# A change to a kernel

A Trainium2 kernel in raw Bass for eight cores. Each change is traced through the code before it is run; then its result is given, and at the end why.

## The inputs

The reference program's inputs, by name, type and shape, before any split over the cores:

~~~text
x: float32 [8, 128, 512]
ctx_4096: float32 [8, 128, 512]
mask_BxSxS2_bk0: bool [8, 128, 128]
L0_attn_q_codes: int32 [512, 4096]
L0_attn_q_scales: float32 [4, 4096]
L0_attn_k_codes: int32 [512, 1024]
L0_attn_k_scales: float32 [4, 1024]
L0_attn_v_codes: int32 [512, 1024]
L0_attn_v_scales: float32 [4, 1024]
L0_attn_o_codes: int32 [4096, 512]
L0_attn_o_scales: float32 [32, 512]
L0_xattn_position_bias: float32 [32, 128, 128]
L0_xattn_ln_weight: float32 [512]
L0_xattn_w_q: float32 [4096, 512]
L0_xattn_w_k: float32 [4096, 512]
L0_xattn_w_v: float32 [4096, 512]
L0_xattn_w_out: float32 [512, 4096]
L0_ffn_gate_w: float32 [8, 512]
L0_ffn_lora_A: float32 [8, 64, 512]
L0_ffn_lora_B: float32 [8, 512, 64]
L1_attn_Wq: float32 [512, 512]
L1_attn_Wk: float32 [512, 128]
L1_attn_Wv: float32 [512, 128]
L1_attn_Wo: float32 [512, 512]
L1_xattn_Wq: float32 [512, 4096]
L1_xattn_bq: float32 [4096]
L1_xattn_Wkv: float32 [512, 2048]
L1_xattn_bkv: float32 [2048]
L1_xattn_Wo: float32 [4096, 512]
L1_xattn_bo: float32 [512]
L1_ffn_weight: float32 [512, 512]
L1_ffn_bias: float32 [512]
L1_ffn_lora_A: float32 [3, 16, 512]
L1_ffn_lora_B: float32 [3, 512, 16]
L1_ffn_lora_start_indices: int32 [4]
~~~

## The kernel

This version passes the check below. Parts that the changes do not touch are left out, as marked.

~~~python
from contextlib import ExitStack
import numpy as np
import concourse.bass as bass
from concourse import mybir
F32 = mybir.dt.float32
F32R = mybir.dt.float32r
I32 = mybir.dt.int32
U8 = mybir.dt.uint8
ALU = mybir.AluOpType
ACT = mybir.ActivationFunctionType
AX = mybir.AxisListType
CORES = 8
S = 128
D = 512
KT = D // 128
NH, HD = 32, 128
G = 4
STEPS = NH // G
NKV = 8
HW1 = D // NH
E, RANK = 8, 64
ADAPTERS, AR = 3, 16
EPS = 1e-5
MASKED = -1e30
HI, LO = 0, 1
TILE = 512
BLOCK = KT * TILE
RAW_SLOTS = 5
SPLIT_SLOTS = 5
NARROW_LAG = 3
BCAST_AHEAD = 3
SELFATT, CROSS0, NARROW, CROSS1 = 0, 1, 2, 3
NORM_OF = {SELFATT: 0, CROSS0: 1, "moe": 2, NARROW: 3, CROSS1: 4, "ffn": 5}
LATE_KV = {0: "k", 1: "v"}
# ... lines 35 to 54 left out
def block_order():
    def steps(layer):
        return [block for s in range(STEPS + 2) for block in step_blocks(layer, s)]
    return ([(SELFATT, "k", 0), (SELFATT, "v", 0)] + steps(SELFATT) + [(CROSS0, "k", 1)] + steps(CROSS0)
            + [("moe", "a", 0), (CROSS1, "k", 1), ("moe", "b", 0), (NARROW, "q", 0), (CROSS1, "v", 0), (NARROW, "o", 0)]
            + steps(CROSS1) + [("ffn", "w", 0)])
ORDER = block_order()
BLOCKS = len(ORDER)
NUMBER = {block: n for n, block in enumerate(ORDER)}
CODE_NUMBER = {}
for _n, _block in enumerate(ORDER):
    if _block[0] == SELFATT:
        CODE_NUMBER[_n] = len(CODE_NUMBER)
CODE_BLOCKS = list(CODE_NUMBER)
CODE_END = max(CODE_NUMBER) + 1
SCALE_ROWS = 64
assert len(CODE_NUMBER) * KT <= 2 * SCALE_ROWS
EARLY_ROWS = [9, 13, 19, 6 * KT]
CODE_ROWS = KT * len(CODE_NUMBER)
def rows_until(n):
    if n + 1 < len(EARLY_ROWS):
        return EARLY_ROWS[n + 1]
    return KT * len([m for m in CODE_NUMBER if m <= n + BCAST_AHEAD])
def pool_tiles(n):
    if n in CODE_NUMBER:
        return 0
    return 1 if ORDER[n][0] == CROSS0 else 2
POOL_TILES = [(n, t) for n in range(BLOCKS) for t in range(pool_tiles(n))]
POOL_LOW_BEFORE = [sum(pool_tiles(m) for m in range(n)) for n in range(BLOCKS + 1)]
def vector_parts(n):
    half = KT // 2
    return [(max(pool_tiles(n), half * h), half * (h + 1)) for h in range(2)
            if n not in CODE_NUMBER and pool_tiles(n) < half * (h + 1)]
DVE_LOW_BEFORE = [sum(len(vector_parts(m)) for m in range(n)) for n in range(BLOCKS + 1)]
SPLIT_BEFORE = [sum(m not in CODE_NUMBER for m in range(n)) for n in range(BLOCKS + 1)]
def as_f32(ap):
    return ap.bitcast(F32)
def nothing(*_):
    pass
def product(pe, out, stationary, moving, first, last, each=nothing, between=nothing):
    for kt in range(KT):
        each(HI, kt)
        for part in (HI, LO):
            pe.matmul(out, stationary(HI, kt), moving(part, kt), start=first and kt == 0 and part == HI, stop=False,
                      skip_group_check=True)
    between()
    for kt in range(KT):
        each(LO, kt)
        done = pe.matmul(out, stationary(LO, kt), moving(HI, kt), start=False, stop=last and kt == KT - 1,
                         skip_group_check=True)
    return done
def product_f32(pe, out, stationary, moving, first, last, each=nothing, between=nothing):
    for kt in range(KT):
        each(kt)
        if kt == KT // 2:
            between()
        done = pe.matmul(out, stationary(kt), moving(kt), start=first and kt == 0, stop=last and kt == KT - 1,
                         skip_group_check=True)
    return done
def heads4(ap):
    return ap.rearrange("p (h k) -> p h k", h=G)
def split_end(task):
    n = NUMBER[task]
    end = n + BCAST_AHEAD + 1
    beyond = SPLIT_SLOTS - BCAST_AHEAD
    return min(end + min(max(end + 1 - CODE_END, 0) // 2, beyond), BLOCKS)
class WeightStream:
    def __init__(self, nc, ctx, dram):
        self.dram = dram
        self.raw = ctx.enter_context(nc.sbuf_tensor("weights_raw", [128, RAW_SLOTS, BLOCK], F32))
        self.split = ctx.enter_context(nc.sbuf_tensor("weights_split", [128, SPLIT_SLOTS, 2, BLOCK], F32R))
        self.loaded = [[ctx.enter_context(nc.semaphore(f"block_loaded{i}_{half}")) for half in range(2)]
                       for i in range(RAW_SLOTS)]
        def sem(name):
            return ctx.enter_context(nc.semaphore(name))
        self.dequantized = sem("tile_dequantized")
        self.high_done = sem("half_block_high")
        self.pool_low = sem("tile_low_gpsimd")
        self.dve_low = sem("block_low_vector")
        self.used = sem("block_used")
        self.next = {"load": 0, "high": 0, "pool": 0, "dve": 0}
    def _take(self, who, end):
        first = self.next[who]
        self.next[who] = max(first, end)
        return range(first, end)
    def raw_tiles(self, n, a, z):
        return self.raw[:, n % RAW_SLOTS, a * TILE:z * TILE]
    def split_tiles(self, n, part, a, z):
        return self.split[:, n % SPLIT_SLOTS, part, a * TILE:z * TILE]
    def wait_loaded(self, eng, n, half):
        eng.wait_ge(self.loaded[n % RAW_SLOTS][half], 16 * (n // RAW_SLOTS + 1))
    def load(self, sp, end):
        for n in self._take("load", end):
            layer, kind, i = ORDER[n]
            for half in range(2):
                a, z = KT // 2 * half, KT // 2 * (half + 1)
                old = n - RAW_SLOTS
                if old in CODE_NUMBER:
                    sp.wait_ge(self.used, old + 1)
                elif old >= 0:
                    if pool_tiles(old) > a:
                        sp.wait_ge(self.pool_low, POOL_LOW_BEFORE[old] + min(pool_tiles(old), z))
                    if pool_tiles(old) < z:
                        sp.wait_ge(self.dve_low, self.vector_done(old, half))
                to = self.raw_tiles(n, a, z)
                if n in CODE_NUMBER:
                    to = to.bitcast(I32)
                sp.dma_start(to, self.dram[layer, kind][i, :, a * TILE:z * TILE]).then_inc(self.loaded[n % RAW_SLOTS][half], 16)
    def high(self, act, end, hold=0):
        half = KT // 2
        for unit in self._take("high", 2 * end - hold):
            n, h = unit // 2, unit % 2
            if n in CODE_NUMBER:
                continue
            if h == 0:
                if n >= SPLIT_SLOTS:
                    act.wait_ge(self.used, n - SPLIT_SLOTS + 1)
            self.wait_loaded(act, n, h)
            act.activation(self.split_tiles(n, HI, half * h, half * (h + 1)),
                           self.raw_tiles(n, half * h, half * (h + 1)), ACT.Copy).then_inc(self.high_done, 1)
    def low_gpsimd(self, pool, end, hold=0):
        for unit in self._take("pool", POOL_LOW_BEFORE[end] - hold):
            n, t = POOL_TILES[unit]
            pool.wait_ge(self.high_done, 2 * SPLIT_BEFORE[n] + 1 + t // 2)
            pool.tensor_tensor(self.split_tiles(n, LO, t, t + 1), self.raw_tiles(n, t, t + 1),
                               as_f32(self.split_tiles(n, HI, t, t + 1)), ALU.subtract).then_inc(self.pool_low, 1)
    def low_vector(self, dve, end):
        for n in self._take("dve", end):
            for a, z in vector_parts(n):
                dve.wait_ge(self.high_done, 2 * SPLIT_BEFORE[n] + z // 2)
                dve.tensor_tensor(self.split_tiles(n, LO, a, z), self.raw_tiles(n, a, z),
                                  as_f32(self.split_tiles(n, HI, a, z)), ALU.subtract).then_inc(self.dve_low, 1)
    def vector_done(self, n, half):
        return DVE_LOW_BEFORE[n + 1] - (half == 0 and len(vector_parts(n)) == 2)
    def wait_half_ready(self, pe, n, half):
        a, z = KT // 2 * half, KT // 2 * (half + 1)
        if pool_tiles(n) > a:
            pe.wait_ge(self.pool_low, POOL_LOW_BEFORE[n] + min(pool_tiles(n), z))
        if pool_tiles(n) < z:
            pe.wait_ge(self.dve_low, self.vector_done(n, half))
    def wait_ready(self, pe, n):
        for half in range(2):
            self.wait_half_ready(pe, n, half)
    def wait_dequantized(self, pe, n, t):
        pe.wait_ge(self.dequantized, KT * CODE_NUMBER[n] + t + 1)
    def tile(self, n, t, part):
        return self.split_tiles(n, part, t, t + 1)
def decoder(nc, a, out):
    with ExitStack() as ctx:
        def sb(name, shape, dt=F32):
            return ctx.enter_context(nc.sbuf_tensor(name, shape, dt))
        def sem(name):
            return ctx.enter_context(nc.semaphore(name))
        stream = WeightStream(nc, ctx, a["blocks"])
        used = stream.used
        x = sb("x_stream", [128, D])
        ident = sb("ident", [128, 128])
        centered = sb("centered", [128, D])
        xT = sb("xT", [128, 2, KT, S], F32R)
        stats, mean_var = sb("stats", [128, 6]), sb("mean_var", [128, 2])
        minus_half = sb("minus_half", [128, 1])
        row_sum, neg_mean, sum_squares, var_eps, radicand, factor, rstd, std = (sb(n, [128, 1]) for n in (
            "row_sum", "neg_mean", "sum_squares", "var_eps", "radicand", "factor", "rstd", "std"))
        contextT = sb("contextT", [128, 2, KT, S], F32R)
        q_tok, k_tok = sb("q_tok", [128, TILE]), sb("k_tok", [128, TILE])
        qT, kT_step = sb("qT", [128, G, S]), sb("kT_step", [128, G, S])
        v_step = sb("v_step", [128, 2, TILE])
        xT_whole, outT_whole = v_step[:, 0].rearrange("p (k t) -> p k t", k=KT), v_step[:, 1]
        kT_all, v_all = sb("kT_all", [128, NKV, S]), sb("v_all", [128, NKV * HD])
        masked_scores = sb("masked_scores", [128, TILE])
        neg_max = sb("neg_max", [128, 3, G])
        exp_sum, inv_sum = (sb(n, [128, 2, G]) for n in ("exp_sum", "inv_sum"))
        exp_sums, inv_sums = (sb(n, [128, NH]) for n in ("exp_sums", "inv_sums"))
        probs = sb("probs", [128, 2, TILE])
        probsT = sb("probsT", [128, TILE])
        outT = sb("outT", [128, 2, TILE], F32R)
        direct, crossed = sb("direct", [128, TILE]), sb("crossed", [128, TILE])
        scales = sb("scales", [128, 2, TILE], F32R)
        row_choice = sb("row_choice", [128, 64], F32R)
        cos0, sin0 = sb("cos0", [128, 2, HD]), sb("sin0", [128, 2, HD])
# ... lines 235 to 267 left out
        banks = {n: ctx.enter_context(nc.psum_tensor(n, [128, TILE], F32)) for n in (
            "y_bank", "proj0_bank", "proj1_bank", "turn0_bank", "turn1_bank", "score_bank", "probsT_bank", "outT_bank")}
        y_bank, proj0, proj1, turn0, turn1, score0, probsT_bank, outT_bank = (b[:] for b in banks.values())
        early_rows = rows_until(NUMBER[SELFATT, "q", 1] - 1)
        def bcast_bank(r):
            free = (proj1, turn1, outT_bank, probsT_bank) if r < early_rows else (proj1, turn1)
            return free[r % len(free)]
        def bcast_before(r):
            same = [old + 1 for old in range(r) if bcast_bank(old) is bcast_bank(r)]
            return same[-1] if same else 0
        norm_banks = (turn0, score0)
        gate = probsT_bank[:, 0:E]
        def slot(layer, s):
            return s % (3 if layer == NARROW else 2)
        TAILS = ((CROSS0, STEPS - 1), (CROSS1, STEPS - 1))
        HALVES = ((0, range(G // 2)), (1, range(G // 2, G)))
        def parts(layer, s):
            return HALVES if (layer, s) in TAILS else ((1, range(G)),)
        def query_parts(layer, s):
            return HALVES if (layer, s) == (CROSS1, 0) else ((1, range(G)),)
        def cols_of(heads):
            return slice(heads.start * S, heads.stop * S)
        def is_second_half(layer, s, part):
            return (layer, s) in TAILS and part == 1
        def probs_slot(layer, s):
            return (probs[:, 0], probs[:, 1], masked_scores[:])[slot(layer, s)]
        def turned_probs(layer, s, part=1):
            if layer == NARROW and s % 2:
                return y_bank, q_tok[:]
            return turn0 if is_second_half(layer, s, part) else probsT_bank, probsT[:]
        def score_bank(layer, s, part=1):
            if layer == NARROW:
                return (score0, turn1, proj0)[slot(layer, s)]
            return turn1 if is_second_half(layer, s, part) else score0
        def query_bank(layer, s, part=1):
            return turn1 if part == 1 and len(query_parts(layer, s)) > 1 else turn0
        def attend_bank(layer, s, part=1):
            return score0 if is_second_half(layer, s, part) else outT_bank
        x_loaded, ident_loaded, context_loaded = sem("x_loaded"), sem("ident_loaded"), sem("context_loaded")
# ... lines 307 to 329 left out
        outT_high, outT_ready = sem("outT_high"), sem("outT_ready")
# ... lines 331 to 339 left out
        def reader(task):
            layer, kind, _ = task
            if layer in (SELFATT, NARROW):
                return "act" if kind == "v" else "dve"
            return "dve" if kind == "v" else "act"
        def bank_of(task):
            layer, kind, i = task
            if layer == NARROW or layer == SELFATT and kind == "q":
                return proj0
            if layer == SELFATT:
                return score0 if (kind, i) == ("v", 0) else y_bank
            if layer == CROSS0:
                return (proj0, proj1)[[t for t in tasks if t[0] == CROSS0].index(task) % 2]
            return proj1 if kind in "kv" and task != (CROSS1, "v", 1) else (proj0, proj1)[i % 2 if kind == "q" else 0]
# ... lines 354 to 357 left out
        def wait_read(eng, task):
            eng.wait_ge(act_read if reader(task) == "act" else dve_read, read_count[task])
        def bank_before(task):
            before = [t for t in tasks[:tasks.index(task)] if t[0] == task[0] and bank_of(t) is bank_of(task)]
            return before[-1] if before else None
        def at(layer, s, part=1):
            return STEPS * layer + s + 1 + sum(tail < (layer, s) for tail in TAILS) + is_second_half(layer, s, part)
        first_of_norm = {(SELFATT, "k", 0), (CROSS0, "q", 0), (NARROW, "q", 0), (CROSS1, "q", 0)}
        def q_turns(layer, s, part=1):
            if layer <= CROSS0:
                return STEPS * layer + s + 1
            return 2 * STEPS + 1 + (s + 1 + part if layer == CROSS1 and s == 0 else s + 2 if layer == CROSS1 else 0)
        def outs(layer, s=0, part=1):
            if layer == "moe":
                return at(CROSS0, STEPS - 1) + 1
            if layer == NARROW:
                return outs("moe") + 1
            return at(layer, s, part) - (STEPS - 2) * (layer == CROSS1)
        def lows(layer, s=0, part=1):
            return outs(layer, s, part) - STEPS
        def at_wide(layer, s, part=1):
            return at(layer, s, part) - STEPS * (layer > NARROW)
        def inversions(layer, s, part=1):
            padded = 0 if layer == SELFATT else at(*((layer, s, part) if layer == CROSS0 else TAILS[0])) - STEPS
            return at_wide(layer, s, part) + padded
        K_TURNS = {}
        for task in tasks:
            if task[1] == "k":
                K_TURNS[task] = len(K_TURNS) + 1
        NARROW_K_TURN = len(K_TURNS) + 1
        ROTATIONS = {}
        for task in [t for t in tasks if t[0] == SELFATT and t[1] in "kq"] + [(NARROW, "q", 0)]:
# ... lines 390 to 395 left out
        def _(sp):
            def load(end):
                stream.load(sp, end)
            sp.dma_start(ident[:], a["ident"]).then_inc(ident_loaded, 16)
# ... lines 400 to 402 left out
            for to, name in ((cos0, "cos0"), (sin0, "sin0")):
                sp.dma_start(to[:], a[name]).then_inc(rope_loaded, 16)
            load(RAW_SLOTS)
            sp.dma_start(causal_raw[:], a["causal"]).then_inc(causal_loaded, 16)
# ... lines 407 to 409 left out
            for to, name in tables:
                sp.dma_start(to[:], a[name]).then_inc(tables_loaded, 16)
            load(2 * RAW_SLOTS + 1)
            for to, name in rows:
                sp.dma_start(to[:], a[name].partition_broadcast(128)).then_inc(rows_loaded, 16)
            sp.dma_start(masked_scores[:], a["contextT"]).then_inc(context_loaded, 16)
            sp.dma_start(small_raw[:], a["small"]).then_inc(small_loaded, 16)
# ... lines 417 to 431 left out
        def _(pe):
            def broadcast_row(r):
                if r % SCALE_ROWS == 0:
                    pe.wait_ge(choice_ready, 1)
                    pe.wait_ge(scales_ready, r // SCALE_ROWS + 1)
                if bcast_before(r) > 0:
                    pe.wait_ge(stream.dequantized, bcast_before(r))
                row = r % SCALE_ROWS
                pe.matmul(bcast_bank(r), row_choice[:, row:row + 1].broadcast_to([128, 128]),
                          scales[:, r // SCALE_ROWS, :], start=True, stop=True).then_inc(bcast_done, 1)
            def turn(bank, tok, last_inc, heads=range(G)):
                for h in heads:
                    last = pe.transpose(bank[:, h * 128:(h + 1) * 128], tok[:, h * 128:(h + 1) * 128], ident[:])
                last.then_inc(last_inc, 1)
            def broadcast_between(n, kt):
                if n < CODE_END:
                    first, end = rows_until(n - 1), rows_until(n)
                    for r in range(first + (end - first) * kt // 4, first + (end - first) * (kt + 1) // 4):
                        broadcast_row(r)
            def stay_busy(products):
                for _ in range(products):
                    pe.matmul(proj0, identR[:], causal4[:].rearrange("p h k -> p (h k)"), start=True, stop=True)
# ... lines 454 to 466 left out
            def wait_input(number, kt):
                if kt % 2 == 0:
                    pe.wait_ge(xT_high, 2 * number + kt // 2 + 1)
            def wait_input_low(number):
                pe.wait_ge(xT_ready, 2 * number)
            def project(task, between=nothing):
# ... lines 473 to 478 left out
                if layer == SELFATT:
                    def each_code(kt):
                        broadcast_between(n, kt)
                        if fresh:
                            wait_input(NORM_OF[layer], kt)
                        stream.wait_dequantized(pe, n, kt)
                    product_f32(pe, bank_of(task), lambda kt: xT_whole[:, kt, :], lambda kt: stream.raw_tiles(n, kt, kt + 1),
                                True, True, each_code, between).then_inc(used, 1)
                    return
                if task == (CROSS0, "k", 0):
                    pe.wait_ge(context_ready, 1)
                if task == (CROSS0, "v", 0):
                    pe.wait_ge(stream.dequantized, KT * len(CODE_NUMBER))
                src = contextT if kind in "kv" and layer in (CROSS0, CROSS1) else xT
                def each(part, kt):
                    if part == HI:
                        broadcast_between(n, kt)
                    if part == HI and kt % 2 == 0:
                        stream.wait_half_ready(pe, n, kt // 2)
                    if fresh and part == HI:
                        wait_input(NORM_OF[layer], kt)
                def before_low():
                    if fresh:
                        wait_input_low(NORM_OF[layer])
                    between()
                product(pe, bank_of(task), lambda p, kt: src[:, p, kt, :], lambda p, kt: stream.tile(n, kt, p),
                        True, True, each, before_low).then_inc(used, 1)
            def output(layer, s, between):
                n = NUMBER[layer, "o", s]
                if layer == SELFATT and s == 0:
                    wait_read(pe, (SELFATT, "v", 1))
                if layer == SELFATT:
                    def each_code(h):
                        broadcast_between(n, h)
                        if h == 0:
                            pe.wait_ge(outT_high, outs(layer, s))
                        stream.wait_dequantized(pe, n, h)
                    product_f32(pe, y_bank, lambda h: outT_whole[:, h * 128:(h + 1) * 128],
                                lambda h: stream.raw_tiles(n, h, h + 1), s == 0, s == STEPS - 1, each_code, between)\
                        .then_inc(used, 1)
                    return
                def each(part, h):
                    if part == HI and h % 2 == 0:
                        stream.wait_half_ready(pe, n, h // 2)
                    for half, heads in parts(layer, s):
                        if h == heads.start:
                            pe.wait_ge(*((outT_high, outs(layer, s, half)) if part == HI else (outT_ready, lows(layer, s, half))))
                product(pe, y_bank, lambda p, h: outT[:, p, h * 128:(h + 1) * 128], lambda p, h: stream.tile(n, h, p),
                        s == 0, s == STEPS - 1, each, between).then_inc(used, 1)
            def turn_probs(layer, s):
                for part, heads in parts(layer, s):
                    if layer == NARROW:
                        pe.wait_ge(exped, at(layer, s))
                    else:
                        pe.wait_ge(probs_ready, at_wide(layer, s, part))
                    turn(turned_probs(layer, s, part)[0], probs_slot(layer, s), probs_turned, heads)
# ... lines 535 to 590 left out
            def turn_q(layer, s):
                if layer == SELFATT:
                    pe.wait_ge(rotated, ROTATIONS[layer, "q", s])
                    if s == 0:
                        pe.wait_ge(k_ready, K_TURNS[layer, "k", 0])
                for part, heads in query_parts(layer, s):
                    if layer != SELFATT:
                        pe.wait_ge(act_read, read_count[layer, "q", s] - 1 + part)
                    turn(query_bank(layer, s, part), q_tok, q_turned, heads)
            def turn_k(task):
                layer, _, i = task
                if layer == SELFATT:
                    pe.wait_ge(rotated, ROTATIONS[task])
                else:
                    wait_read(pe, task)
                    if layer == CROSS1 and i > 0:
                        pe.wait_ge(k_ready, K_TURNS[task] - 1)
                turn(turn0 if layer == SELFATT else turn1, k_tok, k_turned)
            def turn_on_the_way(layer, s):
                if s <= STEPS:
                    turn_probs(layer, s - 1)
                if s < STEPS and layer != SELFATT:
                    turn_q(layer, s)
# ... lines 614 to 640 left out
            def whole_block(task, bank, stationary, first, last_of_sum, each=nothing, between=nothing):
                n = NUMBER[task]
                stream.wait_ready(pe, n)
                product(pe, bank, stationary, lambda p, kt: stream.tile(n, kt, p), first, last_of_sum, each, between)\
                    .then_inc(used, 1)
            def small_product(bank, cols, number, finished):
                product(pe, bank, lambda p, kt: xT[:, p, kt, :], lambda p, kt: small_w[:, p, kt, cols], True, True,
                        lambda part, kt: wait_input(number, kt) if part == HI else None,
                        lambda: wait_input_low(number)).then_inc(finished, 1)
            pe.wait_ge(ident_loaded, 16)
            for r in range(KT // 2):
# ... lines 652 to 672 left out
            turned_outT = lambda p, kt: outT[:, p, kt * 128:(kt + 1) * 128]
            pe.wait_ge(outT_high, outs("moe"))
            whole_block(("moe", "b", 0), y_bank, turned_outT, True, True,
                        between=lambda: pe.wait_ge(outT_ready, lows("moe")))
            norm(NORM_OF[NARROW])
            project((NARROW, "q", 0))
            small_product(outT_bank[:, 0:256], KV1, NORM_OF[NARROW], kv1_done)
            def turn_narrow():
                pe.wait_ge(keys_rotated, 1)
                pe.wait_ge(k_ready, K_TURNS[CROSS1, "k", 1])
                pe.transpose(turn1[:, 0:128], k_tok[:, 0:128], ident[:]).then_inc(k_turned, 1)
                pe.wait_ge(rotated, ROTATIONS[NARROW, "q", 0])
                turn(turn0, q_tok, q_turned)
# ... lines 686 to 697 left out
            stay_busy(4)
            pe.wait_ge(outT_high, outs(NARROW))
            whole_block((NARROW, "o", 0), y_bank, turned_outT, True, True,
                        between=lambda: pe.wait_ge(outT_ready, lows(NARROW)))
            norm(NORM_OF[CROSS1])
            attention(CROSS1)
            norm(NORM_OF["ffn"])
            small_product(proj0[:, 0:ADAPTERS * AR], DOWN, NORM_OF["ffn"], down_done)
            def turn_down():
                pe.wait_ge(down_ready, 1)
                pe.transpose(turn0[0:ADAPTERS * AR, 0:S], down[:], ident[:]).then_inc(down_turned, 1)
            whole_block(("ffn", "w", 0), y_bank, lambda p, kt: xT[:, p, kt, :], True, False, between=turn_down)
            pe.wait_ge(downT_ready, 1)
            pe.matmul(y_bank, downT, up_w[:], start=False, stop=True, skip_group_check=True).then_inc(y_done, 1)
        @block.scalar
        def _(act):
            def high(task, hold=0):
                stream.high(act, split_end(task), hold)
            def norm(number):
                for half in range(2):
# ... lines 718 to 727 left out
                    last.then_inc(xT_high, 1)
            def read_projection(task, to, cols=slice(0, TILE)):
                layer, kind, _ = task
                act.wait_ge(used, NUMBER[task] + 1)
                if kind == "q" or layer == SELFATT:
                    act.wait_ge(factor_ready, NORM_OF[layer] + 1)
                    act.activation(to, bank_of(task)[:, cols], ACT.Copy, scale=factor[:]).then_inc(act_read, 1)
                else:
                    act.activation(to, bank_of(task)[:, cols], ACT.Copy).then_inc(act_read, 1)
            def probs_back(layer, s):
                for part, heads in parts(layer, s):
                    act.wait_ge(probs_turned, at(layer, s, part))
                    act.activation(probsT[:, cols_of(heads)], turned_probs(layer, s, part)[0][:, cols_of(heads)], ACT.Copy)\
                       .then_inc(probsT_ready, 1)
            def exps(layer, s):
                for part, heads in parts(layer, s):
                    act.wait_ge(maxed, at(layer, s, part))
                    src = masked_scores[:] if layer == CROSS0 else score_bank(layer, s, part)
                    for h in heads:
                        sums = exp_sums[:, G * s + h:G * s + h + 1] if layer == NARROW else exp_sum[:, s % 2, h:h + 1]
                        last = act.activation(probs_slot(layer, s)[:, h * S:(h + 1) * S], src[:, h * S:(h + 1) * S], ACT.Exp,
                                              bias=neg_max[:, slot(layer, s), h:h + 1], accum_out=sums)
                    last.then_inc(exped, 1)
            def out_high(layer, s):
                for part, heads in parts(layer, s):
                    act.wait_ge(attended, at(layer, s, part))
                    to = outT_whole[:, cols_of(heads)] if layer == SELFATT else outT[:, HI, cols_of(heads)]
                    act.activation(to, attend_bank(layer, s, part)[:, cols_of(heads)], ACT.Copy)\
                       .then_inc(outT_high, 1)
            def keys_back(task):
                i = task[2]
                act.wait_ge(k_turned, K_TURNS[task])
                to = kT_all[:, G * i:G * (i + 1), :]
                if task[0] == CROSS1:
                    for h in range(G):
                        last = act.activation(to[:, h, :], turn1[:, h * S:(h + 1) * S], ACT.Identity,
                                              bias=bias_k[:, G * i + h:G * i + h + 1])
                else:
                    last = act.activation(to.rearrange("p h k -> p (h k)"), turn0, ACT.Copy)
                last.then_inc(k_ready, 1)
            def queries_back(layer, s):
                act.wait_ge(q_turned, q_turns(layer, s))
                act.activation(qT[:].rearrange("p h k -> p (h k)"), turn0, ACT.Copy).then_inc(q_ready, 1)
            def normalize(layer, s):
                act.wait_ge(inverted, inversions(layer, s))
                for h in range(G):
                    head = probs[:, s % 2, h * S:(h + 1) * S]
                    last = act.activation(head, head, ACT.Copy, scale=inv_sum[:, s % 2, h:h + 1])
                last.then_inc(probs_ready, 1)
            def read_task(task):
                layer, kind, i = task
                if kind == "k":
                    read_projection(task, k_tok[:])
                elif kind == "v":
                    read_projection(task, v_all[:, i * D:(i + 1) * D])
                else:
                    for _, heads in query_parts(layer, i):
                        read_projection(task, q_tok[:, cols_of(heads)], cols_of(heads))
            def attention(layer):
                for s in range(STEPS + 2):
# ... lines 788 to 832 left out
                    if layer == SELFATT and s == 6:
                        act.wait_ge(small_loaded, 16)
                        act.activation(small_w[:, HI], small_raw[:], ACT.Copy).then_inc(small_high, 1)
            def scales_high_part(stack):
                act.wait_ge(scales_loaded[stack], 16)
                act.activation(scales[:, stack, :], scales_raw[:, stack, :], ACT.Copy).then_inc(scales_high, 1)
            scales_high_part(0)
            act.wait_ge(x_loaded, 16)
            act.activation(centered[:], x[:], ACT.Copy, scale=-1.0 / D, accum_out=neg_mean[:]).then_inc(mean_ready, 1)
            act.wait_ge(mean_ready, 1)
            for half in range(2):
# ... lines 844 to 851 left out
            act.activation(causal4[:], causal_raw[:].unsqueeze(1).broadcast_to([128, G, S]), ACT.Copy)\
               .then_inc(causal_ready, 1)
            act.activation(identR[:], ident[:], ACT.Copy).then_inc(causal_ready, 1)
            read_task((SELFATT, "v", 0))
            keys_back((SELFATT, "k", 0))
# ... lines 857 to 871 left out
            act.wait_ge(gated, 2)
            act.activation(outT[:, HI, :], turn0, ACT.Copy).then_inc(outT_high, 1)
            keys_back((CROSS1, "k", 1))
            high((CROSS1, "k", 1))
# ... lines 876 to 882 left out
            act.wait_ge(narrow_out_turned, 1)
            act.activation(outT[:, HI, :], turn0, ACT.Copy).then_inc(outT_high, 1)
            high((NARROW, "o", 0))
            norm(NORM_OF[CROSS1])
            attention(CROSS1)
            norm(NORM_OF["ffn"])
            act.wait_ge(down_turned, 1)
            act.activation(downT, turn0[0:ADAPTERS * AR, 0:S], ACT.Copy).then_inc(downT_ready, 1)
        @block.vector
        def _(dve):
            steps_done = {stats_step: 0, gate_step: 0, adapter_step: 0}
            def chain(instruction, on):
                steps_done[on] += 1
                instruction.then_inc(on, 1)
                dve.wait_ge(on, steps_done[on])
            def dequantize(rows):
                for r in rows:
                    n, kt = CODE_BLOCKS[r // KT], r % KT
                    if kt % 2 == 0:
                        stream.wait_loaded(dve, n, kt // 2)
                    dve.wait_ge(bcast_done, r + 1)
                    raw = stream.raw_tiles(n, kt, kt + 1)
                    dve.scalar_tensor_tensor(raw, raw.bitcast(I32), 8.0, bcast_bank(r), ALU.subtract, ALU.mult)\
                       .then_inc(stream.dequantized, 1)
            def rows_during(task):
                return range(rows_until(NUMBER[task] - 1), rows_until(NUMBER[task]))
            def low(task, hold=0):
                stream.low_vector(dve, split_end(task) - hold)
            def add_y(last_block):
                dve.wait_ge(used, NUMBER[last_block] + 1)
                chain(dve.scalar_tensor_tensor(x[:], y_bank, 1.0, x[:], ALU.mult, ALU.add, accum_out=row_sum[:]), stats_step)
            def norm(number, between=nothing, before_low=nothing):
                for half in range(2) if number != NORM_OF[SELFATT] else ():
                    cols = slice(half * D // 2, (half + 1) * D // 2)
# ... lines 917 to 957 left out
            def rotate(task):
                dve.wait_ge(used, NUMBER[task] + 1)
                if ROTATIONS[task] > 1:
                    dve.wait_ge(rotated, ROTATIONS[task] - 1)
                w, n = HD, G
                table = 0 if task[1] == "q" else 1
                bank = bank_of(task).rearrange("p (h o d) -> p h o d", o=2, d=w // 2)
                to = crossed[:].rearrange("p (h o d) -> p h o d", o=2, d=w // 2)
                dve.scalar_tensor_tensor(direct[:].rearrange("p (h d) -> p h d", d=w),
                                         bank_of(task).rearrange("p (h d) -> p h d", d=w), factor[:],
                                         cos0[:, table, :].unsqueeze(1).broadcast_to([128, n, w]), ALU.mult, ALU.mult)
                for o in range(2):
                    sine = sin0[:, table, o * w // 2:(o + 1) * w // 2]
                    last = dve.scalar_tensor_tensor(to[:, :, o, :], bank[:, :, 1 - o, :], factor[:],
                                                    sine.unsqueeze(1).broadcast_to([128, n, w // 2]), ALU.mult, ALU.mult)
                last.then_inc(dve_read, 1)
            def rotate_narrow(bank, n, table, to_direct, to_crossed, counted):
                w = HW1
                src = bank.rearrange("p (h o d) -> p h o d", o=2, d=w // 2)
                to = to_crossed.rearrange("p (h o d) -> p h o d", o=2, d=w // 2)
                dve.scalar_tensor_tensor(to_direct.rearrange("p (h d) -> p h d", d=w),
                                         bank.rearrange("p (h d) -> p h d", d=w), factor[:],
                                         cos1[:, table, :].unsqueeze(1).broadcast_to([128, n, w]), ALU.mult, ALU.mult)
                for o in range(2):
                    sine = sin1[:, table, o * w // 2:(o + 1) * w // 2]
                    last = dve.scalar_tensor_tensor(to[:, :, o, :], src[:, :, 1 - o, :], factor[:],
                                                    sine.unsqueeze(1).broadcast_to([128, n, w // 2]), ALU.mult, ALU.mult)
                last.then_inc(counted, 1)
            def out_low(layer, s):
                for part, heads in parts(layer, s):
                    dve.wait_ge(outT_high, outs(layer, s, part))
                    cols = cols_of(heads)
                    dve.tensor_tensor(outT[:, LO, cols], attend_bank(layer, s, part)[:, cols], as_f32(outT[:, HI, cols]),
                                      ALU.subtract).then_inc(outT_ready, 1)
            def turned_low(layer):
                dve.wait_ge(outT_high, outs(layer))
                dve.tensor_tensor(outT[:, LO, :], turn0, as_f32(outT[:, HI, :]), ALU.subtract).then_inc(outT_ready, 1)
            def row_max(layer, s):
                for part, heads in parts(layer, s):
                    dve.wait_ge(scored, at(layer, s, part))
                    some = slice(heads.start, heads.stop)
                    scores = heads4(score_bank(layer, s, part))[:, some]
                    if layer == CROSS0:
                        masked = heads4(masked_scores[:])[:, some]
                        dve.wait_ge(head_bias_loaded[s % 3], 16 * (s // 3 + 1))
                        dve.tensor_tensor(masked, scores, head_mask[:, s % 3, some], ALU.add).then_inc(biased, 1)
                        dve.wait_ge(biased, at(layer, s, part) - STEPS)
                        scores = masked
                    dve.tensor_reduce(neg_max[:, slot(layer, s), some], scores, AX.X, ALU.max, negate=True).then_inc(maxed, 1)
            def invert(layer, s, part=1, heads=range(G)):
                dve.wait_ge(exped, at(layer, s, part))
                inv = inv_sum[:, s % 2, heads.start:heads.stop]
                dve.reciprocal(inv, exp_sum[:, s % 2, heads.start:heads.stop]).then_inc(inverted, 1)
                if layer == CROSS0:
                    dve.wait_ge(inverted, inversions(layer, s, part) - 1)
                    dve.tensor_scalar(inv, inv, row_any[:], None, ALU.mult).then_inc(inverted, 1)
            def normalize(layer, s):
                for part, heads in parts(layer, s):
                    invert(layer, s, part, heads)
                    dve.wait_ge(inverted, inversions(layer, s, part))
                    p = heads4(probs_slot(layer, s))[:, heads.start:heads.stop]
                    inv = inv_sum[:, s % 2, heads.start:heads.stop]
                    dve.tensor_tensor(p, p, inv.unsqueeze(2).broadcast_to([128, len(heads), S]), ALU.mult)\
                       .then_inc(probs_ready, 1)
# ... lines 1022 to 1029 left out
                dequantize(rows_during(tasks[0])[2:])
                if q:
                    rotate(q)
                dequantize(rows_during(tasks[1])[:2])
                low(last, hold=int(s > STEPS))
                if q:
                    low(q)
                dequantize(rows_during(tasks[1])[2:])
                if tasks[1][:2] == (SELFATT, "k"):
                    rotate(tasks[1])
                if q:
                    row_max(layer, s)
            def keys_of_step(s):
                dve.wait_ge(k_turned, K_TURNS[CROSS0, "k", s])
                dve.tensor_copy(kT_step[:].rearrange("p h k -> p (h k)"), turn1).then_inc(k_ready, 1)
            def cross_attention_step(layer, s):
                if 0 < s < STEPS and layer == CROSS0:
                    keys_of_step(s)
                if s >= 1:
                    normalize(layer, s - 1)
                if (layer, s) == (CROSS0, 0):
                    values_of_step(1)
                    row_max(layer, s)
                    low((CROSS0, "k", 1))
                if layer == CROSS0:
# ... lines 1055 to 1086 left out
            def values_of_step(s):
                dve.wait_ge(used, NUMBER[CROSS0, "v", s] + 1)
                dve.tensor_copy(v_step[:, s % 2], bank_of((CROSS0, "v", s))).then_inc(dve_read, 1)
            def choose_adapter():
                dve.wait_ge(rows_loaded, 16 * len(rows))
                chain(dve.tensor_copy(starts_f[:], starts_i[:]), adapter_step)
                chain(dve.tensor_tensor(begun[:], batch_number[:].broadcast_to([128, n_starts]), starts_f[:], ALU.is_ge),
                      adapter_step)
                chain(dve.tensor_reduce(begun_count[:], begun[:], AX.X, ALU.add), adapter_step)
                chain(dve.tensor_tensor(adapter_on[:], begun_count[:].broadcast_to([128, ADAPTERS]), adapter_number[:],
                                        ALU.is_equal), adapter_step)
            def values_back(i):
                dve.wait_ge(used, NUMBER[CROSS1, "v", i] + 1)
                dve.wait_ge(bias_v_loaded, 16)
                dve.tensor_tensor(v_all[:, i * D:(i + 1) * D], bank_of((CROSS1, "v", i)),
                                  bias_v[:, i * D:(i + 1) * D], ALU.add).then_inc(dve_read, 1)
            dve.wait_ge(ident_loaded, 16)
            dve.tensor_tensor(row_choice[:], ident[:, 0:64], ident[:, 64:128], ALU.add).then_inc(choice_ready, 1)
            def scales_low(stack):
                dve.wait_ge(scales_high, stack + 1)
                dve.tensor_tensor(scales[64:128, stack, :], scales_raw[64:128, stack, :],
                                  as_f32(scales[64:128, stack, :]), ALU.subtract).then_inc(scales_ready, 1)
# ... lines 1109 to 1159 left out
            chain(dve.tensor_tensor(shares[:], share0[:], share1[:], ALU.add), gate_step)
            dve.wait_ge(used, NUMBER["moe", "a", 0] + 1)
            dve.scalar_tensor_tensor(hidden[:].rearrange("p (e r) -> p e r", e=E),
                                     proj0.rearrange("p (e r) -> p e r", e=E), inverse[:],
# ... lines 1164 to 1169 left out
            low(("moe", "b", 0), hold=2)
            dve.wait_ge(used, NUMBER[NARROW, "q", 0] + 1)
            rotate_narrow(proj0, NH, 0, direct[:], crossed[:], dve_read)
            dve.wait_ge(kv1_done, 1)
# ... lines 1174 to 1226 left out
            def low(task, hold=0):
                stream.low_gpsimd(pool, split_end(task), hold)
            def add_rotated(task, to):
                pool.wait_ge(dve_read, read_count[task])
                pool.tensor_tensor(to[:], direct[:], crossed[:], ALU.add).then_inc(rotated, 1)
            def norm(number):
                if number == NORM_OF[SELFATT]:
                    pool.wait_ge(squares_ready, 1)
                    pool.tensor_scalar(var_eps[:], sum_squares[:], 1.0 / D, EPS, ALU.mult, ALU.add).then_inc(radicand_ready, 1)
                pool.wait_ge(radicand_ready, number + 1)
                rms = number == NORM_OF[CROSS0]
                if rms:
                    pool.tensor_tensor(factor[:], radicand[:], minus_half[:], ALU.pow).then_inc(factor_ready, 1)
                pool.tensor_tensor(rstd[:] if rms else factor[:], var_eps[:], minus_half[:], ALU.pow)\
                    .then_inc(rstd_ready if rms else factor_ready, 1)
            def add_bias(number, bias):
                pool.wait_ge(radicand_ready, number + 1)
                pool.tensor_tensor(x[:], x[:], bias[:], ALU.add).then_inc(x_biased, 1)
# ... lines 1245 to 1290 left out
def tables():
    f = np.float32
    def signed(sin):
        return np.concatenate([-sin, sin], axis=1)
# ... lines 1295 to 1297 left out
    cos0, sin0 = np.tile(np.cos(angle), (1, 2)), signed(np.sin(angle))
# ... lines 1299 to 1306 left out
    cos1, sin1 = np.tile(np.cos(phase), (1, 2)), signed(np.sin(phase))
    def query_and_key(table, width):
        return np.stack([table * f(width ** -0.5), table], axis=1).astype(f)
# ... lines 1310 to 1313 left out
def columns(w):
    n = w.shape[1] // TILE
    return np.ascontiguousarray(w.reshape(KT, 128, n, TILE).transpose(2, 1, 0, 3).reshape(n, 128, BLOCK))
def rows(w):
    n = w.shape[0] // TILE
    return np.ascontiguousarray(w.reshape(n, KT, 128, TILE).transpose(0, 2, 1, 3).reshape(n, 128, BLOCK))
def layout(t):
    c = np.ascontiguousarray
    def rotary(w):
        return w.reshape(w.shape[0], -1, HD // 2, 2).transpose(0, 1, 3, 2).reshape(w.shape[0], -1)
# ... lines 1324 to 1346 left out
    def whole(w):
        return w.reshape(KT, 128, -1).transpose(1, 0, 2)
# ... lines 1349 to 1360 left out
def batch_layout(t, b):
    c = np.ascontiguousarray
    return {"x": c(t["x"][b]),
            "contextT": c(t["ctx_4096"][b].T.reshape(KT, 128, S).transpose(1, 0, 2).reshape(128, KT * S)),
            "mask": c(t["mask_BxSxS2_bk0"][b]), "batch_number": np.full((128, 1), b, np.float32)}
def build_program(block_shapes, shapes):
    nc = bass.Bass("TRN2", target_bir_lowering=False)
    handles = {name: nc.dram_tensor(f"in_{name}", shape, dt, kind="ExternalInput").ap() for name, (shape, dt) in shapes.items()}
    handles["blocks"] = {key: nc.dram_tensor(f"weights_{key[0]}_{key[1]}", shape, dt, kind="ExternalInput").ap()
                         for key, (shape, dt) in block_shapes.items()}
    out = nc.dram_tensor("out_x", (S, D), F32, kind="ExternalOutput").ap()
    decoder(nc, handles, out)
    return nc
def named(arrays):
    return {f"in_{name}": v for name, v in arrays.items()}
def kernel(**inputs):
    from concourse.bass_utils import run_bass_kernel_spmd
    t = {name: np.asarray(v) for name, v in inputs.items()}
    blocks, shared = layout(t)
    own = [batch_layout(t, b) for b in range(CORES)]
    nc = build_program({k: (v.shape, mybir.dt.from_np(v.dtype)) for k, v in blocks.items()},
                       {k: (v.shape, mybir.dt.from_np(v.dtype)) for k, v in (shared | own[0]).items()})
    weights = {f"weights_{layer}_{kind}": v for (layer, kind), v in blocks.items()}
    r = run_bass_kernel_spmd(nc, [weights | named(shared | own[b]) for b in range(CORES)], core_ids=list(range(CORES)))
    return np.stack([r.results[b]["out_x"] for b in range(CORES)])
~~~

## The check

Each version is built for the chip and then run in the instruction-level simulator with its race detector on. The run must end, and the outputs must be finite and agree with the reference within bounds. A version can fail by a data race, a semaphore race, a deadlock, NaN or inf, wrong values, a read of memory that it has not written, or a refusal by the build. The simulator fills memory that was never written with NaN and refuses most reads of bytes that still belong to an earlier tile.

## Change 1, to the kernel above

~~~diff
--- before.py
+++ after.py
@@ -75,18 +75,22 @@
     if n + 1 < len(EARLY_ROWS):
         return EARLY_ROWS[n + 1]
     return KT * len([m for m in CODE_NUMBER if m <= n + BCAST_AHEAD])
+def whole(n):
+    return n in CODE_NUMBER and ORDER[n][1] != "o"
 def pool_tiles(n):
+    if whole(n):
+        return 0
     if n in CODE_NUMBER:
-        return 0
+        return KT
     return 1 if ORDER[n][0] == CROSS0 else 2
 POOL_TILES = [(n, t) for n in range(BLOCKS) for t in range(pool_tiles(n))]
 POOL_LOW_BEFORE = [sum(pool_tiles(m) for m in range(n)) for n in range(BLOCKS + 1)]
 def vector_parts(n):
     half = KT // 2
     return [(max(pool_tiles(n), half * h), half * (h + 1)) for h in range(2)
-            if n not in CODE_NUMBER and pool_tiles(n) < half * (h + 1)]
+            if not whole(n) and pool_tiles(n) < half * (h + 1)]
 DVE_LOW_BEFORE = [sum(len(vector_parts(m)) for m in range(n)) for n in range(BLOCKS + 1)]
-SPLIT_BEFORE = [sum(m not in CODE_NUMBER for m in range(n)) for n in range(BLOCKS + 1)]
+SPLIT_BEFORE = [sum(not whole(m) for m in range(n)) for n in range(BLOCKS + 1)]
 def as_f32(ap):
     return ap.bitcast(F32)
 def nothing(*_):
@@ -116,6 +120,8 @@
 def split_end(task):
     n = NUMBER[task]
     end = n + BCAST_AHEAD + 1
+    if end < BLOCKS and ORDER[end - 1][:2] == (SELFATT, "o"):
+        end -= 1
     beyond = SPLIT_SLOTS - BCAST_AHEAD
     return min(end + min(max(end + 1 - CODE_END, 0) // 2, beyond), BLOCKS)
 class WeightStream:
@@ -149,7 +155,7 @@
             for half in range(2):
                 a, z = KT // 2 * half, KT // 2 * (half + 1)
                 old = n - RAW_SLOTS
-                if old in CODE_NUMBER:
+                if old >= 0 and whole(old):
                     sp.wait_ge(self.used, old + 1)
                 elif old >= 0:
                     if pool_tiles(old) > a:
@@ -164,12 +170,15 @@
         half = KT // 2
         for unit in self._take("high", 2 * end - hold):
             n, h = unit // 2, unit % 2
-            if n in CODE_NUMBER:
+            if whole(n):
                 continue
             if h == 0:
                 if n >= SPLIT_SLOTS:
                     act.wait_ge(self.used, n - SPLIT_SLOTS + 1)
-            self.wait_loaded(act, n, h)
+            if n in CODE_NUMBER:
+                self.wait_dequantized(act, n, half * (h + 1) - 1)
+            else:
+                self.wait_loaded(act, n, h)
             act.activation(self.split_tiles(n, HI, half * h, half * (h + 1)),
                            self.raw_tiles(n, half * h, half * (h + 1)), ACT.Copy).then_inc(self.high_done, 1)
     def low_gpsimd(self, pool, end, hold=0):
@@ -219,7 +228,7 @@
         q_tok, k_tok = sb("q_tok", [128, TILE]), sb("k_tok", [128, TILE])
         qT, kT_step = sb("qT", [128, G, S]), sb("kT_step", [128, G, S])
         v_step = sb("v_step", [128, 2, TILE])
-        xT_whole, outT_whole = v_step[:, 0].rearrange("p (k t) -> p k t", k=KT), v_step[:, 1]
+        xT_whole = v_step[:, 0].rearrange("p (k t) -> p k t", k=KT)
         kT_all, v_all = sb("kT_all", [128, NKV, S]), sb("v_all", [128, NKV * HD])
         masked_scores = sb("masked_scores", [128, TILE])
         neg_max = sb("neg_max", [128, 3, G])
@@ -374,7 +383,7 @@
                 return outs("moe") + 1
             return at(layer, s, part) - (STEPS - 2) * (layer == CROSS1)
         def lows(layer, s=0, part=1):
-            return outs(layer, s, part) - STEPS
+            return outs(layer, s, part)
         def at_wide(layer, s, part=1):
             return at(layer, s, part) - STEPS * (layer > NARROW)
         def inversions(layer, s, part=1):
@@ -507,16 +516,6 @@
                 n = NUMBER[layer, "o", s]
                 if layer == SELFATT and s == 0:
                     wait_read(pe, (SELFATT, "v", 1))
-                if layer == SELFATT:
-                    def each_code(h):
-                        broadcast_between(n, h)
-                        if h == 0:
-                            pe.wait_ge(outT_high, outs(layer, s))
-                        stream.wait_dequantized(pe, n, h)
-                    product_f32(pe, y_bank, lambda h: outT_whole[:, h * 128:(h + 1) * 128],
-                                lambda h: stream.raw_tiles(n, h, h + 1), s == 0, s == STEPS - 1, each_code, between)\
-                        .then_inc(used, 1)
-                    return
                 def each(part, h):
                     if part == HI and h % 2 == 0:
                         stream.wait_half_ready(pe, n, h // 2)
@@ -751,8 +750,7 @@
             def out_high(layer, s):
                 for part, heads in parts(layer, s):
                     act.wait_ge(attended, at(layer, s, part))
-                    to = outT_whole[:, cols_of(heads)] if layer == SELFATT else outT[:, HI, cols_of(heads)]
-                    act.activation(to, attend_bank(layer, s, part)[:, cols_of(heads)], ACT.Copy)\
+                    act.activation(outT[:, HI, cols_of(heads)], attend_bank(layer, s, part)[:, cols_of(heads)], ACT.Copy)\
                        .then_inc(outT_high, 1)
             def keys_back(task):
                 i = task[2]
@@ -1039,6 +1037,8 @@
                     rotate(tasks[1])
                 if q:
                     row_max(layer, s)
+                if 1 <= s <= STEPS:
+                    out_low(layer, s - 1)
             def keys_of_step(s):
                 dve.wait_ge(k_turned, K_TURNS[CROSS0, "k", s])
                 dve.tensor_copy(kT_step[:].rearrange("p h k -> p (h k)"), turn1).then_inc(k_ready, 1)
~~~

### Trace

1. The diff in order.
- `whole(n)` is true for a code block that is not an "o" block. `pool_tiles` is 0 for whole blocks and 4 for SELFATT "o". `vector_parts` and `SPLIT_BEFORE` follow it.
- `split_end` drops one block when block n+3 is a SELFATT "o".
- `load` takes the `used` wait only for whole blocks.
- `high` now splits "o" blocks, after `dequantized`.
- `outT_whole` goes away; `v_step[:, 1]` loses that alias.
- `lows` is now equal to `outs`.
- `output` loses its SELFATT branch, and the generic branch serves all layers.
- `out_high` always writes `outT[:, HI]`.
- The vector self-attention step gains `out_low(layer, s - 1)` for s = 1 to 8.

2. Counts for a SELFATT "o" block. `pool_tiles` = 4. `vector_parts` gives (max(4,0), 2) and (max(4,2), 4), both filtered since 4 < 2 and 4 < 4 are false, so VectorE takes no part. `POOL_TILES` gets t = 0..3. `SPLIT_BEFORE` counts it once, and `high` increments `high_done` twice. Pool waits for `2 * SPLIT_BEFORE[n] + 1 + t // 2`: first half for t = 0, 1 and both for t = 2, 3. In `wait_half_ready`, half 0 asks `POOL_LOW_BEFORE[n] + 2` and half 1 asks `+ 4`. These agree.

3. Does ScalarE read a raw tile before dequantization? `wait_dequantized(act, n, half * (h + 1) - 1)` gives t = 1 for h = 0 and t = 3 for h = 1, so `4 * CODE_NUMBER[n] + 2` and `+ 4`. VectorE increments `dequantized` per row in row order, on completion. The wait covers the two tiles read. Closed by that line.

4. Can `load` overwrite a raw slot still read? For an old "o" block, half 0 waits for `pool_low` at `POOL_LOW_BEFORE[old] + min(4, 2)`, half 1 for `+ 4`. Pool's subtraction follows `high_done`, which follows the ScalarE read, which follows dequantization. The chain covers all three users. `pool_tiles(old) < z` is 4 < 4 at most, so there is no vector wait. Closed.

5. Operands. Pool subtracts SBUF tiles into an SBUF F32R tile, with no PSUM operand. VectorE `out_low` reads one PSUM tensor, `attend_bank` = `outT_bank`, and one SBUF tensor. Its wait is `outT_high >= outs(layer, s)`, so the ScalarE copy of the same bank has completed; the two reads do not collide. Legal.

6. `outT_ready` counts. The eight added `out_low` calls each increment once, for s - 1 = 0..7. Hence CROSS0's first is the ninth, and `at(CROSS0, 0)` = 8 + 0 + 1 = 9. `lows` = `outs` matches. The moe and narrow values also shift by eight. Closed.

7. Which waits and work went away with the SELFATT branch of `output`? It held three calls per h: `broadcast_between(n, h)`, the wait for `outT_high`, and `stream.wait_dequantized`. The generic `each(part, h)` has `wait_half_ready` and the `outT_high`/`outT_ready` waits. `wait_half_ready` replaces the third. Nothing in the generic `each` calls `broadcast_between`. The printed `project` calls it only for its own n. The `between` argument was passed alongside `each_code` before and is unchanged.

8. Do "o" blocks own rows? `broadcast_between(n, kt)` issues rows `rows_until(n - 1)` to `rows_until(n)` for n < `CODE_END`. `rows_until` has early values 9, 13, 19, 24 for n = -1..2; thereafter it is 4 times the number of code blocks with m <= n + 3. For n = 3 with block 6 a code block this is 28, so block n carries the four rows of block n + 3. A SELFATT "o" block n has n < `CODE_END` by construction. Its range is nonempty whenever block n + 3 is a code block. `step_blocks` is left out, so exact numbers of the "o" blocks are not printed. There are `STEPS` = 8 of them for s = 0..7, and the first is followed by the later seven and the remaining queries. Block n + 3 after an early "o" is therefore a SELFATT block unless other layers' blocks were mixed in there; the `end -= 1` hunk itself expects "o" blocks to stand three ahead of SELFATT-time tasks.

9. Take such an "o" block with rows R..R+3. Before the change its four h trips issued one row each: `first + 4 * kt // 4` to `first + 4 * (kt + 1) // 4`. Now none is issued. After the previous block `bcast_done` stands at R. The next issuing block starts at row R+4, past the early rows, with banks alternating `proj1` and `turn1`. There `bcast_before(R+4)` is old + 1 with old = R+2, so R+3. The PE waits for `dequantized >= R+3`.

10. Can VectorE supply this? `dequantize` for row R waits for `bcast_done >= R + 1`, and the count is R. VectorE's ranges were not changed; they cover every row, since `rows_during` is the same range as the PE's. Thus `dequantized` stops at R or below, while the PE needs R+3. Only `broadcast_row` increments `bcast_done` in the printed lines. Neither can move.

11. Could a wrong row satisfy the VectorE wait first, giving wrong values or a race? It would need row R+4 to be issued, and the PE is held before that matmul by the wait of step 9. If the next issuer lies behind a block whose tiles come from R..R+3, the PE stops sooner at `wait_dequantized` or at `pool_low`, which needs `high`, which needs `dequantized`. Either way it is a stop.

12. Does the PE overwrite `outT_bank` while the added `out_low` reads it? The next attend follows or precedes `output` in `attention`, which is left out in part. The generic `output` waits for `outT_ready`, which would order it if it comes first. Not decided by printed lines. `v_step[:, 1]` no longer holds `outT_whole`.

13. Weighing. Splitting, counts and slot reuse hold. The removed branch took the scale-row broadcasts of the "o" blocks with it. The consumer still waits for them, on every schedule, so the forecast is a stop during self-attention: the PE at `dequantized >= R+3` and VectorE at `bcast_done >= R+1`. The possible overlap at `outT_bank` ranks below, being undecided.

Verdict before the run: it deadlocks (chance of passing: 3 in 100).

### Result

The version deadlocked.

~~~text
DeadlockException: Deadlock detected!
simulate(): machine quiescent with 5 timeline(s) still parked — deadlock:
  Core 0: PE waits for DVE, DVE waits for PE.
  Core 0: PE is stuck at I-646 (EventSemaphore, just before kernel.py:449): tile_dequantized (Sem110) is 40 and must be >= 43. DVE I-3432 (TensorScalarPtr, kernel.py:903) would add 1, but comes 1 instruction after I-3431, where DVE is stuck; 39 more instructions would add to it.
  Core 0: DVE is stuck at I-3431 (EventSemaphore, just before kernel.py:903): scale_broadcast (Sem144) is 40 and must be >= 41. PE I-647 (Matmult, kernel.py:449) would add 1, but comes 1 instruction after I-646, where PE is stuck; 23 more instructions would add to it.
  Core 0: ACT is stuck at I-2548 (EventSemaphore, just before kernel.py:747): row_max (Sem161) is 2 and must be >= 3. DVE I-3441 (TensorReduce, kernel.py:1004) would add 1, but comes 10 instructions after I-3431, where DVE is stuck; 31 more instructions would add to it.
  Core 0: SP is stuck at I-109 (EventSemaphore, just before kernel.py:168): block_used (Sem114) is 8 and must be >= 9. PE I-661 (Matmult, kernel.py:115) would add 1, but comes 15 instructions after I-646, where PE is stuck; 68 more instructions would add to it.
  Core 0: PL is stuck at I-4245 (EventSemaphore, just before kernel.py:1231): projection_read_vector (Sem152) is 5 and must be >= 6. DVE I-3460 (TensorScalarPtr, kernel.py:969) would add 1, but comes 29 instructions after I-3431, where DVE is stuck; 15 more instructions would add to it.
~~~

## Trying a fix

Steps 7 to 10 found this fault. R is 40: VectorE has `tile_dequantized` at 40 and needs `scale_broadcast` 41, while the PE needs 43 before row 44. The generic `each` of `output` must issue the block's rows again, at the high trips, where `bcast_before` expects them.

~~~diff
--- before.py
+++ after.py
@@ -518,4 +518,6 @@
                     wait_read(pe, (SELFATT, "v", 1))
                 def each(part, h):
+                    if part == HI:
+                        broadcast_between(n, h)
                     if part == HI and h % 2 == 0:
                         stream.wait_half_ready(pe, n, h // 2)
~~~

Four high trips issue four rows, once each, in row order; the low trips issue none, and `broadcast_between` does nothing from `CODE_END` on. The count of `bcast_done` matches `dequantize` again. `block_used` at 8 shows that earlier blocks finished. The remaining risks are the left-out order of later `out_low`, attend and Pool work, and `between` now coming after all four rows. They could hide a second stop or an overlap on `outT_bank`, but passing is likelier. Chance of passing: 70 in 100.

The patched version passed the check.

The run confirms that issuing the rows again in the HI pass of `output` ends the deadlock; it was not run on a chip. The patch adds no wait beyond those of `broadcast_row`, and keeps the whole split of the "o" blocks. Two phrases of the try need correction. `bcast_before` goes by row numbers alone, so it fixes the order of the rows and not the trips that issue them. "Four high trips issue four rows" holds for the block at the stop, but from block `CODE_END - 3` on the range of `broadcast_between` is empty and no row is issued. The order of the left-out `out_low`, attend and Pool work passed here but was not tested alone.

## Why change 1 failed

The deciding rule comes from the code: a wait needs an increment that can still be issued. Before the change, the SELFATT branch of `output` issued each block's scale rows through `each_code`, and that kept the PE's broadcasts in step with `rows_during` on VectorE. A chip would also hang (not run): both engines run their own in-order instruction streams and meet only through semaphores.

The trace in hindsight. Steps 7 to 10 decided it. Step 7 is false in one detail: "It held three calls per h" counts the `outT_high` wait, which stood under `if h == 0` and ran once; only the other two ran per h. Step 8 left the "o" block numbers open, since `step_blocks` is not printed; the message now shows that such a block had four rows. Step 12 left the order at `outT_bank` open on left-out lines. The patched version keeps the same `out_low` calls and the simulator reports no conflict there, which settles nothing about a chip.

To carry over. When a special-case branch is removed in favour of a generic one, list every call in its per-iteration callback, and check that each one that feeds another engine's semaphore count is still made for those blocks.
